# A change to a kernel

A Trainium2 kernel in raw Bass. Each change is traced through the code before it is run; then its result is given, and at the end why.

## The inputs

The reference program's inputs, by name, type and shape:

~~~text
dense_ctx: float32 [1024, 16]
ids: int32 [1024, 39]
tbl_0: float32 [12500, 16]
tbl_1: float32 [125000, 16]
tbl_2: float32 [1250, 16]
tbl_3: float32 [1250, 16]
tbl_4: float32 [125000, 16]
tbl_5: float32 [1250, 16]
tbl_6: float32 [1000, 16]
tbl_7: float32 [12500, 16]
tbl_8: float32 [12500, 16]
tbl_9: float32 [1000, 16]
tbl_10: float32 [1250, 16]
tbl_11: float32 [12500, 16]
tbl_12: float32 [1250, 16]
tbl_13: float32 [12500, 16]
tbl_14: float32 [125000, 16]
tbl_15: float32 [1250, 16]
tbl_16: float32 [12500, 16]
tbl_17: float32 [12500, 16]
tbl_18: float32 [1000, 16]
tbl_19: float32 [1000, 16]
tbl_20: float32 [1000, 16]
tbl_21: float32 [125000, 16]
tbl_22: float32 [1250, 16]
tbl_23: float32 [1000, 16]
tbl_24: float32 [12500, 16]
tbl_25: float32 [125000, 16]
tbl_26: float32 [1000, 16]
tbl_27: float32 [12500, 16]
tbl_28: float32 [125000, 16]
tbl_29: float32 [1250, 16]
tbl_30: float32 [1250, 16]
tbl_31: float32 [125000, 16]
tbl_32: float32 [1000, 16]
tbl_33: float32 [12500, 16]
tbl_34: float32 [125000, 16]
tbl_35: float32 [1250, 16]
tbl_36: float32 [1250, 16]
tbl_37: float32 [1000, 16]
tbl_38: float32 [1000, 16]
W_top1: float32 [272, 512]
b_top1: float32 [512]
W_top2: float32 [512, 256]
b_top2: float32 [256]
W_top3: float32 [256, 1]
L0_rec_w0: float32 [39, 39, 128]
L0_rec_w1: float32 [39, 64, 128]
L0_rec_w2: float32 [39, 64, 128]
L0_rec_b0: float32 [128]
L0_rec_b1: float32 [128]
L0_rec_b2: float32 [128]
~~~

## The kernel

This version passes the check below.

~~~python
from contextlib import ExitStack
import numpy as np
import concourse.bass as bass
from concourse import mybir
BATCH, FIELDS, DIM, DENSE = 1024, 39, 16, 16
SIZE = 128
HALF = SIZE // 2
HID1, HID2 = 512, 256
ST = 128
SAMPLE_TILES = BATCH // ST
COLS = 512
CT = ST * DIM // COLS
COLUMN_TILES = SAMPLE_TILES * CT
PARTS = 3
STACK = PARTS * FIELDS
DISTANCES = (FIELDS - 1) // 2
PAIR_BLOCKS = 3
PAIR_ROWS = PAIR_BLOCKS * FIELDS
PAIR_CHUNKS = -(-(DISTANCES + 1) // PAIR_BLOCKS)
PAIR_TAIL = (DISTANCES + 1 - PAIR_BLOCKS * (PAIR_CHUNKS - 1)) * FIELDS
ROWS = FIELDS * HALF
CHUNKS = -(-ROWS // 128)
TAIL = ROWS - 128 * (CHUNKS - 1)
GROUP = 4
GROUPS = CHUNKS // GROUP
SPLIT = {1: (1, 2, 3, 4), 2: (1, 2, 3)}
WHOLE = {la: tuple(g for g in range(GROUPS) if g not in SPLIT[la]) for la in (1, 2)}
GPSIMD_LOW = (2, 1)
LOW_BY_VECTOR = {la: tuple(g for g in SPLIT[la] if (la, g) != GPSIMD_LOW) for la in (1, 2)}
PAIR_GROUPS = ((0, 4), (4, PAIR_CHUNKS))
BC_ITEMS = CHUNKS // 2
RING = 4
SPLIT_RING = 2
WORK = [(la, g) for la in (1, 2) for g in range(GROUPS)]
SPLIT_WORK = [x for x in WORK if x[1] in SPLIT[x[0]]]
PER_TILE = {0: len(PAIR_GROUPS), 1: GROUPS, 2: GROUPS}
FIRST_ITEMS = -(-PAIR_CHUNKS // 2)
GATHERS = FIELDS // (CT - 1)
EARLY = 30
assert CT * len(WORK) % RING == 0 and CT * len(SPLIT_WORK) % SPLIT_RING == 0
def buffer_of(work, ring, k, what):
    return (len(work) * k + work.index(what)) % ring
def user_before(work, ring, k, what):
    tile, n = divmod(len(work) * k + work.index(what) - ring, len(work))
    return tile, work[n]
def selections():
    out = [("parts", 0, 0), ("left", 0, 0)] + [("right", 0, i) for i in range(FIRST_ITEMS)]
    out += [("rows", 0, i) for i in range(BC_ITEMS)] + [("left", 1, 0), ("parts", 0, 1)]
    for j in range(COLUMN_TILES):
        here = [("left", j + 2, 0)] + [("rows", j + 1, i) for i in range(BC_ITEMS)]
        out += [x for x in here if 0 <= x[1] < COLUMN_TILES]
        if j > 0 and j % 2 and j // CT + 1 < SAMPLE_TILES:
            out.append(("parts", j // CT + 1, j % CT // 2))
    return out
SELECTIONS = selections()
def build(nc, dense, ids, tables, w0_fwd, w0_rev, w1, w2, w_top1, w_top2, columns, select, select_right, identity, out):
    f32, f32r, bf16, i32 = mybir.dt.float32, mybir.dt.float32r, mybir.dt.bfloat16, mybir.dt.int32
    ACT, ALU = mybir.ActivationFunctionType, mybir.AluOpType
    with ExitStack() as ctx:
        def sb(name, shape, dt=f32):
            return ctx.enter_context(nc.sbuf_tensor(name, shape, dt))
        def ps(name, shape):
            return ctx.enter_context(nc.psum_tensor(name, shape, f32))
        def sem(name):
            return ctx.enter_context(nc.semaphore(name))
        select_sb = sb("select_sb", [STACK, 1 + CHUNKS, 128], bf16)
        identity_sb = sb("identity_sb", [128, 128], bf16)
        w0_sb = sb("w0_sb", [PAIR_ROWS, PAIR_CHUNKS, SIZE])
        w_whole = {la: sb(f"w{la}_whole", [128, len(WHOLE[la]) * GROUP, SIZE]) for la in (1, 2)}
        w_high = {la: sb(f"w{la}_high", [128, len(SPLIT[la]) * GROUP, SIZE], f32r) for la in (1, 2)}
        w_low = {la: sb(f"w{la}_low", [128, len(SPLIT[la]) * GROUP, SIZE], f32r) for la in (1, 2)}
        columns_sb = sb("columns_sb", [128, 3 + HID1 // 128 + 2 * (HID2 // 128)])
        bias_sb = columns_sb[:, 0:3]
        bias_top1_sb = columns_sb[:, 3:3 + HID1 // 128]
        bias_top2_sb = columns_sb[:, 3 + HID1 // 128:3 + HID1 // 128 + HID2 // 128]
        top3_sb = columns_sb[:, 3 + HID1 // 128 + HID2 // 128:]
        top1_sb = sb("top1_sb", [128, 2, HID1])
        top1_dense_sb = sb("top1_dense_sb", [DENSE, HID1])
        top2_sb = sb("top2_sb", [128, HID1 // 128, HID2])
        index_sb = sb("index_sb", [ST, FIELDS], i32)
        rows_sb = sb("rows_sb", [ST, FIELDS, DIM])
        rest_sb = sb("rest_sb", [ST, DIM, FIELDS])
        parts_sb = sb("parts_sb", [ST, DIM, PARTS, FIELDS], bf16)
        stacked = sb("stacked", [STACK, CT, COLS], bf16)
        pair_ops = sb("pair_ops", [128, 1 + PAIR_CHUNKS, COLS])
        x0_rows = sb("x0_rows", [128, CHUNKS, COLS])
        products = sb("products", [128, RING, GROUP, COLS])
        prod_high = sb("prod_high", [128, SPLIT_RING, GROUP, COLS], f32r)
        prod_low = sb("prod_low", [128, SPLIT_RING, GROUP, COLS], f32r)
        direct01 = sb("direct01", [128, 2, COLS])
        direct2 = sb("direct2", [128, 2, COLS])
        running = sb("running", [128, 2, ST])
        features = sb("features", [128, 2, ST])
        dense_sb = sb("dense_sb", [DENSE, ST])
        hidden1 = sb("hidden1", [128, HID1 // 128, ST])
        hidden2 = sb("hidden2", [128, HID2 // 128, ST])
        y_sb = sb("y_sb", [1, BATCH])
        z_ps = ps("z_ps", [128, 3, COLS])
        sel_ps = ps("sel_ps", [128, 2, 2, COLS])
        top_ps = ps("top_ps", [128, COLS])
        s_index = sem("index_loaded")
        s_const = sem("consts_loaded")
        s_w0 = sem("w0_loaded")
        s_wstage = sem("split_weights_loaded")
        s_wwhole = sem("whole_weights_loaded")
        s_top = sem("top_weights_loaded")
        s_bias = sem("biases_loaded")
        s_dense = sem("dense_loaded")
        s_stored = sem("y_stored")
        s_gathered_first = [sem("first_rows_gathered"), sem("rest_of_first_rows_gathered")]
        s_gathered = sem("rows_gathered")
        s_part_early = sem("early_parts_ready")
        s_rest_early = sem("early_rests_ready")
        s_part = sem("parts_ready")
        s_rest = sem("rests_ready")
        s_transposed = sem("parts_transposed")
        s_stacked = sem("stacked_ready")
        s_left_made = sem("left_side_selected")
        s_left = sem("left_side_ready")
        s_bc_made = sem("x0_rows_selected")
        s_bc_ready = sem("x0_rows_ready")
        s_first_made = sem("first_right_sides_selected")
        s_first = sem("first_products_ready")
        s_right = [sem(f"right_sides{g}_copied") for g in range(len(PAIR_GROUPS))]
        s_prod = {la: sem(f"products{la}_ready") for la in (0, 1, 2)}
        s_high = {la: sem(f"high{la}_ready") for la in (1, 2)}
        s_low = {la: sem(f"low{la}_ready") for la in (1, 2)}
        s_low_gpsimd = sem("low_ready_from_gpsimd")
        s_used = {la: sem(f"high{la}_used") for la in (1, 2)}
        s_mm = {la: sem(f"group{la}_contracted") for la in (0, 1, 2)}
        s_z = {la: sem(f"z{la}_taken") for la in (0, 1, 2)}
        s_wprep = sem("weights_prepared")
        s_sum = sem("sum_steps")
        s_h1 = sem("hidden1_contracted")
        s_h1r = sem("hidden1_ready")
        s_h2 = sem("hidden2_contracted")
        s_h2r = sem("hidden2_ready")
        s_y = sem("y_contracted")
        s_yr = sem("y_ready")
        def count(per_tile, u, k, more):
            return u * (CT * per_tile) + (per_tile * k + more)
        def number(u):
            return isinstance(u, int)
        def real(u, k):
            return not number(u) or 0 <= CT * u + k < COLUMN_TILES
        def selection_buffer(kind, u, k, i):
            per = 1 if kind == "parts" else CT
            at = 0 if number(u) else 1
            n = SELECTIONS.index((kind, per * at + k, i))
            if n < 2:
                return n % 2, None, 0
            before, tile, item = SELECTIONS[n - 2]
            if before == "parts":
                return n % 2, s_stacked, u * 2 + (2 * (tile - at) + item + 1)
            tile -= CT * at
            if before == "right":
                return n % 2, s_first, item + 1
            if before == "left":
                return n % 2, s_left, count(1, u, tile, 1)
            return n % 2, s_bc_ready, count(BC_ITEMS, u, tile, item + 1)
        def low_made(u, k, layer, g):
            if (layer, g) == GPSIMD_LOW:
                return s_low_gpsimd, count(1, u, k, 1)
            return s_low[layer], count(len(LOW_BY_VECTOR[layer]), u, k, LOW_BY_VECTOR[layer].index(g) + 1)
        def low_operands(k, layer, g):
            buffer = buffer_of(SPLIT_WORK, SPLIT_RING, k, (layer, g))
            return (prod_low[:, buffer, :, :], products[:, buffer_of(WORK, RING, k, (layer, g)), :, :],
                    prod_high[:, buffer, :, :].bitcast(f32), ALU.subtract)
        def wait(eng, s, value):
            if not isinstance(value, int) or value > 0:
                eng.wait_ge(s, value)
        select_right_sb = products[0:STACK, RING - 1, :, :].rearrange("p g c -> p (g c)").bitcast(bf16)[:, 0:PAIR_CHUNKS * 128].rearrange("p (c m) -> p c m", m=128)
        n_prep = 2 + 4
        n_stage = sum(len(SPLIT[la]) + 2 * (GROUPS - 1 in SPLIT[la]) for la in (1, 2))
        n_whole = sum(len(WHOLE[la]) + 2 * (GROUPS - 1 in WHOLE[la]) for la in (1, 2))
        block = ctx.enter_context(nc.Block())
        @block.sync
        def _(sp):
            ids_v = ids.rearrange("(t p) f -> t p f", p=ST)
            dense_v = dense.rearrange("c (t p) -> t c p", p=ST)
            def rights(u, k):
                if not real(u, k):
                    return
                if number(u) and CT * u + k == 1:
                    sp.wait_ge(s_left, 2)
                    sp.wait_ge(s_mm[0], PER_TILE[0])
                else:
                    sp.wait_ge(s_z[0], count(3, u, k - 1, 1))
                for g, (a, b) in enumerate(PAIR_GROUPS):
                    for c in range(a, b):
                        for n in range(PAIR_BLOCKS):
                            block = PAIR_BLOCKS * c + n
                            if block <= DISTANCES:
                                j = (block + 1) % (DISTANCES + 1)
                                sp.dma_start(pair_ops[FIELDS * n:FIELDS * (n + 1), 1 + c, :],
                                             pair_ops[j:j + FIELDS, 0, :]).then_inc(s_right[g], 16)
            def load_index(t):
                sp.dma_start(index_sb[:, :], ids_v[t, :, :]).then_inc(s_index, 16)
            load_index(0)
            sp.dma_start(identity_sb[:, :], identity).then_inc(s_const, 16)
            sp.dma_start(select_sb[:, :, :], select).then_inc(s_const, 16)
            sp.dma_start(select_right_sb, select_right).then_inc(s_const, 16)
            full = PAIR_CHUNKS - 1
            sp.dma_start(w0_sb[:, 0:full, :], w0_fwd[0:full * PAIR_ROWS, :].rearrange("(c p) s -> p c s", p=PAIR_ROWS)).then_inc(s_w0, 16)
            sp.dma_start(w0_sb[0:PAIR_TAIL, full, :], w0_fwd[full * PAIR_ROWS:, :]).then_inc(s_w0, 16)
            rev = products[:, 0, :, :].rearrange("p g c -> p (g c)").rearrange("p (c s) -> p c s", s=SIZE)
            sp.dma_start(rev[0:PAIR_ROWS, 0:full, :], w0_rev[0:full * PAIR_ROWS, :].rearrange("(c p) s -> p c s", p=PAIR_ROWS)).then_inc(s_w0, 16)
            sp.dma_start(rev[0:FIELDS, full, :], w0_rev[full * PAIR_ROWS:, :]).then_inc(s_w0, 16)
            sp.dma_start(columns_sb[:, :], columns).then_inc(s_bias, 16)
            for n, (layer, w) in enumerate(((1, w1), (2, w2))):
                stage = products[:, 1 + n, :, :].rearrange("p g c -> p (g c)").rearrange("p (c s) -> p c s", s=SIZE)
                for groups, dst, done in ((SPLIT[layer], stage, s_wstage), (WHOLE[layer], w_whole[layer], s_wwhole)):
                    for i, g in enumerate(groups):
                        have = GROUP if g < GROUPS - 1 else GROUP - 1
                        row = g * GROUP * 128
                        sp.dma_start(dst[:, i * GROUP:i * GROUP + have, :],
                                     w[row:row + 128 * have, :].rearrange("(c p) s -> p c s", p=128)).then_inc(done, 16)
                        if have < GROUP:
                            for p in (0, HALF):
                                sp.dma_start(dst[p:p + TAIL, i * GROUP + have, :], w[row + 128 * have:, :]).then_inc(done, 16)
            sp.wait_ge(s_gathered_first[0], 16 * EARLY)
            sp.wait_ge(s_gathered_first[1], 16 * (FIELDS - EARLY))
            load_index(1)
            sp.dma_start(top1_sb[0:HALF, 0, :], w_top1[HALF:SIZE, :]).then_inc(s_top, 16)
            sp.dma_start(top1_sb[HALF:SIZE, 0, :], w_top1[0:HALF, :]).then_inc(s_top, 16)
            sp.dma_start(top1_sb[:, 1, :], w_top1[SIZE:2 * SIZE, :]).then_inc(s_top, 16)
            sp.dma_start(top1_dense_sb[:, :], w_top1[2 * SIZE:, :]).then_inc(s_top, 16)
            sp.dma_start(top2_sb[:, :, :], w_top2.rearrange("(m p) n -> p m n", p=128)).then_inc(s_top, 16)
            for k in (1, 2):
                rights(0, k)
            with sp.Fori(0, SAMPLE_TILES - 1) as u:
                for k in range(1, CT + 1):
                    rights(u, k + 2)
                    if k == 1:
                        load_index(u + 2)
                        sp.dma_start(dense_sb[:, :], dense_v[u, :, :]).then_inc(s_dense, 16)
            rights(0, COLUMN_TILES - 1)
            sp.wait_ge(s_h1, SAMPLE_TILES - 1)
            sp.dma_start(dense_sb[:, :], dense_v[SAMPLE_TILES - 1, :, :]).then_inc(s_dense, 16)
            sp.wait_ge(s_yr, SAMPLE_TILES)
            sp.dma_start(out.rearrange("b one -> one b"), y_sb[:, :]).then_inc(s_stored, 16)
            sp.wait_ge(s_stored, 16)
        @block.gpsimd
        def _(pool):
            def gather(fields, done):
                for f in fields:
                    nc.gpsimd.indirect_dma_start(
                        out=rows_sb[:, f, :], out_offset=None, in_=tables[f],
                        in_offset=bass.IndirectOffsetOnAxis(ap=index_sb[:, f:f + 1], axis=0),
                    ).then_inc(done, 16)
            def rest(t, n):
                pool.wait_ge(s_part, t * PARTS + n + 1)
                src = rest_sb[:, :, :] if n else rows_sb[:, :, :].rearrange("p f d -> p d f")
                nc.gpsimd.tensor_tensor(rest_sb[:, :, :], src, parts_sb[:, :, n, :], ALU.subtract).then_inc(s_rest, 1)
            def sums(u, k):
                q = k % CT
                for n, direct in enumerate((direct01, direct2)):
                    if n == 0:
                        pool.wait_ge(s_z[0], count(3, u, k, 3))
                        pool.wait_ge(s_z[1], count(3, u, k, 3))
                    else:
                        pool.wait_ge(s_z[2], count(1, u, k, 1))
                    src = direct[:, k % 2, :]
                    half, whole, run = src[:, 0:COLS // 2], src[:, 0:ST], running[:, n, :]
                    nc.gpsimd.tensor_tensor(half, half, src[:, COLS // 2:COLS], ALU.add).then_inc(s_sum, 1)
                    pool.wait_ge(s_sum, count(6, u, k, 3 * n + 1))
                    if q == 0:
                        nc.gpsimd.tensor_tensor(run, whole, half[:, ST:2 * ST], ALU.add).then_inc(s_sum, 2)
                        continue
                    nc.gpsimd.tensor_tensor(whole, whole, half[:, ST:2 * ST], ALU.add).then_inc(s_sum, 1)
                    pool.wait_ge(s_sum, count(6, u, k, 3 * n + 2))
                    if q < CT - 1:
                        nc.gpsimd.tensor_tensor(run, run, whole, ALU.add).then_inc(s_sum, 1)
                    else:
                        nc.gpsimd.tensor_tensor(features[:, n, :], run, whole, ALU.add).then_inc(s_sum, 1)
            def pair_products(u, k):
                if not real(u, k):
                    return
                for g, (a, b) in enumerate(PAIR_GROUPS):
                    blocks = min(PAIR_BLOCKS * b, DISTANCES + 1) - PAIR_BLOCKS * a
                    pool.wait_ge(s_right[g], count(16 * blocks, u, k, 0))
                    left = pair_ops[0:PAIR_ROWS, 0:1, :].broadcast_to([PAIR_ROWS, b - a, COLS])
                    right = pair_ops[0:PAIR_ROWS, 1 + a:1 + b, :]
                    nc.gpsimd.tensor_tensor(right, left, right, ALU.mult).then_inc(s_prod[0], 1)
            def low(u, k):
                layer, g = GPSIMD_LOW
                tile, (la, gb) = user_before(SPLIT_WORK, SPLIT_RING, k, GPSIMD_LOW)
                wait(pool, s_mm[la], count(GROUPS, u, tile, gb + 1))
                pool.wait_ge(s_high[layer], count(len(SPLIT[layer]), u, k, SPLIT[layer].index(g) + 1))
                nc.gpsimd.tensor_tensor(*low_operands(k, layer, g)).then_inc(s_low_gpsimd, 1)
            pool.wait_ge(s_index, 16)
            gather(range(EARLY), s_gathered_first[0])
            gather(range(EARLY, FIELDS), s_gathered_first[1])
            pool.wait_ge(s_index, 2 * 16)
            pool.wait_ge(s_part, PARTS)
            gather(range(2 * GATHERS), s_gathered)
            pair_products(0, 1)
            gather(range(2 * GATHERS, FIELDS), s_gathered)
            low(0, 0)
            with pool.Fori(0, SAMPLE_TILES - 1) as u:
                for k in range(1, CT + 1):
                    pair_products(u, k + 1)
                    if k == 1:
                        rest(u + 1, 0)
                    sums(u, k - 1)
                    if k == 1:
                        rest(u + 1, 1)
                        pool.wait_ge(s_index, (u + 3) * 16)
                        pool.wait_ge(s_part, (u + 2) * PARTS)
                    else:
                        gather(range((k - 2) * GATHERS, (k - 1) * GATHERS), s_gathered)
                    low(u, k)
            for k in range(COLUMN_TILES - CT + 1, COLUMN_TILES):
                pair_products(0, k + 1)
                sums(0, k - 1)
                low(0, k)
            sums(0, COLUMN_TILES - 1)
            pool.wait_ge(s_gathered, 16 * FIELDS * SAMPLE_TILES)
        @block.tensor
        def _(pe):
            def transposes(u, t, h):
                buffer, taken, value = selection_buffer("parts", u, t, h)
                pe.wait_ge(s_part, (u + t) * PARTS + PARTS)
                if taken is not None:
                    pe.wait_ge(taken, value)
                dst = sel_ps[:, buffer, 0, :].bitcast(bf16)
                for d in range(DIM // 2):
                    last = nc.tensor.transpose(
                        dst[0:STACK, d * ST:(d + 1) * ST],
                        parts_sb[:, h * (DIM // 2) + d, :, :].rearrange("p s f -> p (s f)"), identity_sb[:, :])
                last.then_inc(s_transposed, 1)
            def select_left(u, k):
                if not real(u, k):
                    return
                buffer, taken, value = selection_buffer("left", u, k, 0)
                if taken is not None:
                    pe.wait_ge(taken, value)
                if k % 2 == 0:
                    pe.wait_ge(s_stacked, u * 2 + (k // 2 + 1))
                nc.tensor.matmul(sel_ps[:, buffer, 0, :], select_sb[:, 0, :], stacked[:, k % CT, :],
                                 start=True, stop=True).then_inc(s_left_made, 1)
            def select_rows(u, k, i):
                if not real(u, k):
                    return
                buffer, taken, value = selection_buffer("rows", u, k, i)
                pe.wait_ge(taken, value)
                for n in range(2):
                    last = nc.tensor.matmul(sel_ps[:, buffer, n, :], select_sb[:, 1 + 2 * i + n, :],
                                            stacked[:, k % CT, :], start=True, stop=True)
                last.then_inc(s_bc_made, 1)
            def contract(u, k, layer, g, parts=("high", "low")):
                if not real(u, k):
                    return
                z = z_ps[:, layer, :]
                if g == 0:
                    wait(pe, s_z[layer], count({0: 3, 1: 3, 2: 1}[layer], u, k, 0))
                    if layer < 2:
                        wait(pe, s_prod[layer + 1], count(GROUPS, u, k, 0))
                if layer == 0:
                    if number(u) and CT * u + k == 0:
                        pe.wait_ge(s_first, -(-PAIR_GROUPS[g][1] // 2))
                    else:
                        pe.wait_ge(s_prod[0], count(PER_TILE[0], u, k - 1, g + 1))
                    for c in range(*PAIR_GROUPS[g]):
                        rows = PAIR_ROWS if c < PAIR_CHUNKS - 1 else PAIR_TAIL
                        last = nc.tensor.matmul(z, w0_sb[0:rows, c, :], pair_ops[0:rows, 1 + c, :],
                                                start=(c == 0), stop=(c == PAIR_CHUNKS - 1))
                elif g in WHOLE[layer]:
                    buffer = buffer_of(WORK, RING, k, (layer, g))
                    pe.wait_ge(s_prod[layer], count(GROUPS, u, k, g + 1))
                    for n in range(GROUP):
                        c = GROUP * g + n
                        rows = 128 if c < CHUNKS - 1 else TAIL
                        last = nc.tensor.matmul(z, w_whole[layer][0:rows, WHOLE[layer].index(g) * GROUP + n, :],
                                                products[0:rows, buffer, n, :],
                                                start=(c == 0), stop=(c == CHUNKS - 1))
                else:
                    i = SPLIT[layer].index(g)
                    buffer = buffer_of(SPLIT_WORK, SPLIT_RING, k, (layer, g))
                    rows = [128 if GROUP * g + n < CHUNKS - 1 else TAIL for n in range(GROUP)]
                    if "high" in parts:
                        pe.wait_ge(s_high[layer], count(len(SPLIT[layer]), u, k, i + 1))
                        for n, p in enumerate(rows):
                            c = i * GROUP + n
                            high = prod_high[0:p, buffer, n, :]
                            nc.tensor.matmul(z, w_high[layer][0:p, c, :], high, start=(g == 0 and n == 0), stop=False)
                            last = nc.tensor.matmul(z, w_low[layer][0:p, c, :], high, start=False, stop=False)
                        last.then_inc(s_used[layer], 1)
                    if "low" not in parts:
                        return
                    pe.wait_ge(*low_made(u, k, layer, g))
                    for n, p in enumerate(rows):
                        last = nc.tensor.matmul(z, w_high[layer][0:p, i * GROUP + n, :], prod_low[0:p, buffer, n, :],
                                                start=False, stop=(g == GROUPS - 1 and n == GROUP - 1))
                last.then_inc(s_mm[layer], 1)
            def mlp1(t, halves=(0, 1)):
                if 0 in halves:
                    pe.wait_ge(s_sum, t * (6 * CT) + (6 * CT - 3))
                    pe.wait_ge(s_dense, t * 16 + 16)
                    for m in range(HID1 // 128):
                        cols = slice(m * 128, (m + 1) * 128)
                        nc.tensor.matmul(top_ps[:, cols], top1_sb[:, 0, cols], features[:, 0, :], start=(m == 0), stop=False)
                        nc.tensor.matmul(top_ps[:, cols], top1_dense_sb[:, cols], dense_sb[:, :], start=False, stop=False)
                if 1 in halves:
                    pe.wait_ge(s_sum, t * (6 * CT) + 6 * CT)
                    for m in range(HID1 // 128):
                        cols = slice(m * 128, (m + 1) * 128)
                        last = nc.tensor.matmul(top_ps[:, cols], top1_sb[:, 1, cols], features[:, 1, :], start=False, stop=(m == HID1 // 128 - 1))
                    last.then_inc(s_h1, 1)
            def mlp2(t):
                pe.wait_ge(s_h1r, t * (HID1 // 128) + HID1 // 128)
                for m in range(HID2 // 128):
                    cols = slice(m * 128, (m + 1) * 128)
                    for c in range(HID1 // 128):
                        last = nc.tensor.matmul(top_ps[:, cols], top2_sb[:, c, cols], hidden1[:, c, :],
                                                start=(c == 0), stop=(c == HID1 // 128 - 1))
                last.then_inc(s_h2, 1)
            def mlp3(t):
                pe.wait_ge(s_h2r, t * (HID2 // 128) + HID2 // 128)
                for c in range(HID2 // 128):
                    last = nc.tensor.matmul(top_ps[0:1, 0:ST], top3_sb[:, c:c + 1], hidden2[:, c, :],
                                            start=(c == 0), stop=(c == HID2 // 128 - 1))
                last.then_inc(s_y, 1)
            def mlp(u, k, layer):
                if k % CT == 0 and k > 0:
                    layer(u + (k // CT - 1))
            def period(u, k):
                for g in range(GROUPS):
                    contract(u, k, 1, g)
                select_left(u, k + 2)
                select_rows(u, k + 1, 0)
                contract(u, k + 1, 0, 0)
                select_rows(u, k + 1, 1)
                contract(u, k, 2, 0)
                select_rows(u, k + 1, 2)
                select_rows(u, k + 1, 3)
                mlp(u, k, mlp1)
                contract(u, k, 2, 1, ("high",))
                contract(u, k + 1, 0, 1)
                select_rows(u, k + 1, 4)
                contract(u, k, 2, 1, ("low",))
                select_rows(u, k + 1, 5)
                mlp(u, k, mlp2)
                contract(u, k, 2, 2)
                if number(u) and CT * u + k == COLUMN_TILES - 1:
                    mlp1(SAMPLE_TILES - 1, (0,))
                select_rows(u, k + 1, 6)
                select_rows(u, k + 1, 7)
                contract(u, k, 2, 3)
                select_rows(u, k + 1, 8)
                mlp(u, k, mlp3)
                contract(u, k, 2, 4)
                select_rows(u, k + 1, 9)
                if k > 0 and k % 2 and k // CT + 1 < SAMPLE_TILES:
                    transposes(u, k // CT + 1, k % CT // 2)
            def select_first(i):
                buffer, taken, value = selection_buffer("right", 0, 0, i)
                pe.wait_ge(taken, value)
                for n, c in enumerate(range(2 * i, min(2 * i + 2, PAIR_CHUNKS))):
                    last = nc.tensor.matmul(sel_ps[:, buffer, n, :], select_right_sb[:, c, :], stacked[:, 0, :], start=True, stop=True)
                last.then_inc(s_first_made, 1)
            pe.wait_ge(s_const, 3 * 16)
            transposes(0, 0, 0)
            select_left(0, 0)
            for i in range(FIRST_ITEMS):
                select_first(i)
            pe.wait_ge(s_wprep, 2)
            select_rows(0, 0, 0)
            select_rows(0, 0, 1)
            contract(0, 0, 0, 0)
            contract(0, 0, 0, 1)
            for i in range(2, BC_ITEMS):
                select_rows(0, 0, i)
            select_left(0, 1)
            transposes(0, 0, 1)
            pe.wait_ge(s_wprep, n_prep)
            pe.wait_ge(s_wwhole, n_whole * 16)
            period(0, 0)
            pe.wait_ge(s_top, 5 * 16)
            with pe.Fori(0, SAMPLE_TILES - 1) as u:
                for k in range(1, CT + 1):
                    period(u, k)
            for k in range(COLUMN_TILES - CT + 1, COLUMN_TILES):
                period(0, k)
            mlp1(SAMPLE_TILES - 1, (1,))
            mlp2(SAMPLE_TILES - 1)
            mlp3(SAMPLE_TILES - 1)
        @block.vector
        def _(dve):
            def product(u, k, layer, g):
                tile, (la, gb) = user_before(WORK, RING, k, (layer, g))
                if gb in WHOLE[la]:
                    wait(dve, s_mm[la], count(GROUPS, u, tile, gb + 1))
                else:
                    wait(dve, *low_made(u, tile, la, gb))
                if layer == 1:
                    dve.wait_ge(s_bc_ready, count(BC_ITEMS, u, k, 2 * g + 2))
                if g == 0:
                    dve.wait_ge(s_z[layer - 1], count(3, u, k, 3))
                xk = z_ps[:, layer - 1:layer, :].broadcast_to([128, GROUP, COLS])
                nc.vector.tensor_tensor(products[:, buffer_of(WORK, RING, k, (layer, g)), :, :],
                                        x0_rows[:, GROUP * g:GROUP * (g + 1), :], xk, ALU.mult).then_inc(s_prod[layer], 1)
            def low(u, k, layer, g):
                tile, (la, gb) = user_before(SPLIT_WORK, SPLIT_RING, k, (layer, g))
                wait(dve, s_mm[la], count(GROUPS, u, tile, gb + 1))
                dve.wait_ge(s_high[layer], count(len(SPLIT[layer]), u, k, SPLIT[layer].index(g) + 1))
                nc.vector.tensor_tensor(*low_operands(k, layer, g)).then_inc(s_low[layer], 1)
            def period(u, k):
                for g in (0, 1, 2):
                    product(u, k, 1, g)
                low(u, k, 1, 1)
                low(u, k, 1, 2)
                product(u, k, 1, 3)
                product(u, k, 1, 4)
                low(u, k, 1, 3)
                low(u, k, 1, 4)
                for g in range(GROUPS):
                    product(u, k, 2, g)
                low(u, k, 2, 2)
                low(u, k, 2, 3)
            def split_first(fields, gathered, value, part_done, rest_done):
                dve.wait_ge(gathered, value)
                for n in range(PARTS):
                    src = rows_sb[:, fields, :].rearrange("p f d -> p d f") if n == 0 else rest_sb[:, :, fields]
                    if n > 0:
                        dve.wait_ge(rest_done, n)
                    nc.vector.tensor_copy(parts_sb[:, :, n, fields], src).then_inc(part_done, 1)
                    if n < PARTS - 1:
                        dve.wait_ge(part_done, n + 1)
                        nc.vector.tensor_tensor(rest_sb[:, :, fields], src, parts_sb[:, :, n, fields], ALU.subtract).then_inc(rest_done, 1)
            full = PAIR_CHUNKS - 1
            rev = products[:, 0, :, :].rearrange("p g c -> p (g c)").rearrange("p (c s) -> p c s", s=SIZE)
            dve.wait_ge(s_w0, 4 * 16)
            nc.vector.tensor_tensor(w0_sb[:, 0:full, :], w0_sb[:, 0:full, :], rev[0:PAIR_ROWS, 0:full, :], ALU.add).then_inc(s_wprep, 1)
            nc.vector.tensor_tensor(w0_sb[0:FIELDS, full, :], w0_sb[0:FIELDS, full, :], rev[0:FIELDS, full, :], ALU.add).then_inc(s_wprep, 1)
            dve.wait_ge(s_wstage, n_stage * 16)
            for n, layer in enumerate((1, 2)):
                stage = products[:, 1 + n, :, :].rearrange("p g c -> p (g c)").rearrange("p (c s) -> p c s", s=SIZE)[:, 0:len(SPLIT[layer]) * GROUP, :]
                nc.vector.tensor_copy(w_high[layer][:, :, :], stage).then_inc(s_wprep, 1)
                dve.wait_ge(s_wprep, 2 + 2 * n + 1)
                nc.vector.tensor_tensor(w_low[layer][:, :, :], stage, w_high[layer][:, :, :].bitcast(f32), ALU.subtract).then_inc(s_wprep, 1)
            dve.wait_ge(s_wprep, n_prep)
            split_first(slice(0, EARLY), s_gathered_first[0], 16 * EARLY, s_part_early, s_rest_early)
            split_first(slice(EARLY, FIELDS), s_gathered_first[1], 16 * (FIELDS - EARLY), s_part, s_rest)
            for i in range(FIRST_ITEMS):
                n = min(2, PAIR_CHUNKS - 2 * i)
                buffer, _, _ = selection_buffer("right", 0, 0, i)
                dve.wait_ge(s_left, 1)
                dve.wait_ge(s_first_made, i + 1)
                nc.vector.tensor_tensor(pair_ops[0:PAIR_ROWS, 1 + 2 * i:1 + 2 * i + n, :], sel_ps[0:PAIR_ROWS, buffer, 0:n, :],
                                        pair_ops[0:PAIR_ROWS, 0:1, :].broadcast_to([PAIR_ROWS, n, COLS]), ALU.mult).then_inc(s_first, 1)
            period(0, 0)
            with dve.Fori(0, SAMPLE_TILES - 1) as u:
                for k in range(1, CT + 1):
                    period(u, k)
            for k in range(COLUMN_TILES - CT + 1, COLUMN_TILES):
                period(0, k)
        @block.scalar
        def _(act):
            def part(t, n):
                if n == 0:
                    act.wait_ge(s_gathered, t * (16 * FIELDS))
                    act.wait_ge(s_transposed, t * 2)
                    src = rows_sb[:, :, :].rearrange("p f d -> p d f")
                else:
                    act.wait_ge(s_rest, t * (PARTS - 1) + n)
                    src = rest_sb[:, :, :]
                nc.scalar.activation(parts_sb[:, :, n, :], src, ACT.Copy).then_inc(s_part, 1)
            def take_transposed(u, t, h):
                buffer, _, _ = selection_buffer("parts", u, t, h)
                act.wait_ge(s_transposed, (u + t) * 2 + h + 1)
                nc.scalar.activation(stacked[:, 2 * h:2 * h + 2, :].rearrange("p q c -> p (q c)"),
                                     sel_ps[:, buffer, 0, :].bitcast(bf16)[0:STACK, :], ACT.Copy).then_inc(s_stacked, 1)
            def take_left(u, k):
                if not real(u, k):
                    return
                buffer, _, _ = selection_buffer("left", u, k, 0)
                act.wait_ge(s_left_made, count(1, u, k, 1))
                if number(u) and CT * u + k == 1:
                    act.wait_ge(s_first, FIRST_ITEMS)
                else:
                    wait(act, s_prod[0], count(PER_TILE[0], u, k - 1, 0))
                nc.scalar.activation(pair_ops[:, 0, :], sel_ps[:, buffer, 0, :], ACT.Copy).then_inc(s_left, 1)
            def take_rows(u, k, i):
                if not real(u, k):
                    return
                buffer, _, _ = selection_buffer("rows", u, k, i)
                act.wait_ge(s_bc_made, count(BC_ITEMS, u, k, i + 1))
                if i % 2 == 0:
                    wait(act, s_prod[2], count(GROUPS, u, k - 1, i // 2 + 1))
                nc.scalar.activation(x0_rows[:, 2 * i:2 * i + 2, :], sel_ps[:, buffer, :, :], ACT.Copy).then_inc(s_bc_ready, 1)
            def high(u, k, layer, g):
                tile, (la, gb) = user_before(SPLIT_WORK, SPLIT_RING, k, (layer, g))
                wait(act, s_used[la], count(len(SPLIT[la]), u, tile, SPLIT[la].index(gb) + 1))
                if (la, gb) == GPSIMD_LOW:
                    wait(act, *low_made(u, tile, la, gb))
                act.wait_ge(s_prod[layer], count(GROUPS, u, k, g + 1))
                nc.scalar.activation(prod_high[:, buffer_of(SPLIT_WORK, SPLIT_RING, k, (layer, g)), :, :],
                                     products[:, buffer_of(WORK, RING, k, (layer, g)), :, :], ACT.Copy).then_inc(s_high[layer], 1)
            def relu(dst, src, bias, done):
                nc.scalar.activation(dst, src, ACT.Relu, bias=bias).then_inc(done, 1)
            def take_z(u, k, layer):
                if not real(u, k):
                    return
                act.wait_ge(s_mm[layer], count(PER_TILE[layer], u, k, PER_TILE[layer]))
                z, bias = z_ps[:, layer, :], bias_sb[:, layer:layer + 1]
                summed = k - 2 if number(u) or k >= 2 else k - 1
                if layer < 2:
                    dst = direct01[HALF:SIZE, k % 2, :] if layer == 0 else direct01[0:HALF, k % 2, :]
                    wait(act, s_sum, count(6, u, summed, 3))
                    relu(dst, z[HALF:SIZE, :], bias[HALF:SIZE, :], s_z[layer])
                    act.wait_ge(s_z[layer], count(3, u, k, 1))
                    relu(z[HALF:SIZE, :], z[0:HALF, :], bias[0:HALF, :], s_z[layer])
                    act.wait_ge(s_z[layer], count(3, u, k, 2))
                    relu(z[0:HALF, :], z[0:HALF, :], bias[0:HALF, :], s_z[layer])
                else:
                    if number(u) or k > 0:
                        wait(act, s_sum, count(6, u, summed, 6))
                    else:
                        act.wait_ge(s_sum, count(6, u, 0, 3))
                    relu(direct2[:, k % 2, :], z, bias, s_z[2])
            def mlp_relu1(t):
                act.wait_ge(s_h1, t + 1)
                for m in range(HID1 // 128):
                    relu(hidden1[:, m, :], top_ps[:, m * 128:(m + 1) * 128], bias_top1_sb[:, m:m + 1], s_h1r)
            def mlp_relu2(t):
                act.wait_ge(s_h2, t + 1)
                for m in range(HID2 // 128):
                    relu(hidden2[:, m, :], top_ps[:, m * 128:(m + 1) * 128], bias_top2_sb[:, m:m + 1], s_h2r)
            def mlp_out(t):
                act.wait_ge(s_y, t + 1)
                nc.scalar.activation(y_sb[:, bass.ds(t * ST, ST)], top_ps[0:1, 0:ST], ACT.Copy).then_inc(s_yr, 1)
            def mlp(u, k, step):
                if k % CT == 0 and k > 0:
                    step(u + (k // CT - 1))
            def next_part(u, k, n):
                if k > 0 and k % CT == 1 and k // CT + 1 < SAMPLE_TILES:
                    part(u + (k // CT + 1), n)
            def period(u, k):
                high(u, k, 1, 1)
                high(u, k, 1, 2)
                next_part(u, k, 0)
                if k > 0:
                    take_rows(u, k, 9)
                    if k - 1 > 0 and (k - 1) % 2 and (k - 1) // CT + 1 < SAMPLE_TILES:
                        take_transposed(u, (k - 1) // CT + 1, (k - 1) % CT // 2)
                    take_z(u, k - 1, 2)
                high(u, k, 1, 3)
                high(u, k, 1, 4)
                next_part(u, k, 1)
                take_left(u, k + 2)
                take_z(u, k, 1)
                take_rows(u, k + 1, 0)
                take_rows(u, k + 1, 1)
                high(u, k, 2, 1)
                next_part(u, k, 2)
                take_rows(u, k + 1, 2)
                take_rows(u, k + 1, 3)
                mlp(u, k, mlp_relu1)
                take_z(u, k + 1, 0)
                high(u, k, 2, 2)
                take_rows(u, k + 1, 4)
                high(u, k, 2, 3)
                mlp(u, k, mlp_relu2)
                for i in (5, 6, 7):
                    take_rows(u, k + 1, i)
                mlp(u, k, mlp_out)
                take_rows(u, k + 1, 8)
            act.wait_ge(s_bias, 16)
            take_transposed(0, 0, 0)
            take_left(0, 0)
            take_rows(0, 0, 0)
            take_rows(0, 0, 1)
            take_z(0, 0, 0)
            for i in range(2, BC_ITEMS):
                take_rows(0, 0, i)
            take_left(0, 1)
            take_transposed(0, 0, 1)
            period(0, 0)
            with act.Fori(0, SAMPLE_TILES - 1) as u:
                for k in range(1, CT + 1):
                    period(u, k)
            for k in range(COLUMN_TILES - CT + 1, COLUMN_TILES):
                period(0, k)
            take_z(0, COLUMN_TILES - 1, 2)
            mlp_relu1(SAMPLE_TILES - 1)
            mlp_relu2(SAMPLE_TILES - 1)
            mlp_out(SAMPLE_TILES - 1)
def pair_order():
    h = np.tile(np.arange(FIELDS), DISTANCES + 1)
    j = np.repeat(np.append(np.arange(1, DISTANCES + 1), 0), FIELDS)
    return h, (h + j) % FIELDS
def selection(want):
    return (np.arange(STACK)[:, None, None] % FIELDS == want[None]).astype(np.float32)
def wanted_rows():
    want = np.full((1 + CHUNKS, 128), -1)
    want[0, :PAIR_ROWS] = np.tile(np.arange(FIELDS), PAIR_BLOCKS)
    want[1:] = np.minimum(np.arange(CHUNKS * 128) // HALF, FIELDS - 1).reshape(CHUNKS, 128)
    return want
def wanted_right():
    want = np.full((PAIR_CHUNKS, 128), -1)
    right = np.append(pair_order()[1], np.full(PAIR_ROWS * PAIR_CHUNKS - (DISTANCES + 1) * FIELDS, -1))
    want[:, :PAIR_ROWS] = right.reshape(PAIR_CHUNKS, PAIR_ROWS)
    return want
def kernel(**inputs):
    import ml_dtypes
    import concourse.bacc as bacc
    from concourse.bass_utils import run_bass_kernel_spmd
    a = {name: np.ascontiguousarray(x) for name, x in inputs.items()}
    left, right = pair_order()
    w0 = a["L0_rec_w0"]
    arrays = {
        "dense": np.ascontiguousarray(a["dense_ctx"].T),
        "ids": np.concatenate([a["ids"], np.zeros((ST, FIELDS), a["ids"].dtype)]),
        "w0_fwd": w0[left, right],
        "w0_rev": w0[right, left][:DISTANCES * FIELDS],
        "w1": a["L0_rec_w1"].reshape(ROWS, SIZE),
        "w2": a["L0_rec_w2"].reshape(ROWS, SIZE),
        "w_top1": a["W_top1"], "w_top2": a["W_top2"],
        "columns": np.concatenate([a[n].reshape(-1, 128) for n in ("L0_rec_b0", "L0_rec_b1", "L0_rec_b2", "b_top1", "b_top2", "W_top3")]).T,
        "select": selection(wanted_rows()).astype(ml_dtypes.bfloat16),
        "select_right": selection(wanted_right()).astype(ml_dtypes.bfloat16),
        "identity": np.eye(128, dtype=ml_dtypes.bfloat16),
    }
    for f in range(FIELDS):
        arrays[f"tbl_{f}"] = a[f"tbl_{f}"]
    arrays = {f"in_{name}": np.ascontiguousarray(x) for name, x in arrays.items()}
    nc = bacc.Bacc("TRN2", target_bir_lowering=False, num_devices=1)
    ap = {name[3:]: nc.dram_tensor(name, x.shape, mybir.dt.from_np(x.dtype), kind="ExternalInput").ap()
          for name, x in arrays.items()}
    out = nc.dram_tensor("out_y", (BATCH, 1), mybir.dt.float32, kind="ExternalOutput").ap()
    build(nc, tables=[ap.pop(f"tbl_{f}") for f in range(FIELDS)], out=out, **ap)
    r = run_bass_kernel_spmd(nc, [arrays], core_ids=[0])
    return r.results[0]["out_y"]
~~~

## The check

Each version is built for the chip and then run in the instruction-level simulator with its race detector on. The run must end, and the outputs must be finite and agree with the reference within bounds. A version can fail by a data race, a semaphore race, a deadlock, NaN or inf, wrong values, a read of memory that it has not written, or a refusal by the build. The simulator fills memory that was never written with NaN and refuses most reads of bytes that still belong to an earlier tile. The race detector takes semaphore waits and drains, with what follows from them, as order. Queue order serves between TensorE's matmuls and transposes, except in the row-tile case below; on another engine it does not order a compute instruction's write after an earlier compute instruction's read, whatever the distance. It also counts as data races, when nothing orders them, two engines on one PSUM bank and 32-partition quadrant, reads included; two matmuls from different row tiles of one tiling mode into one bank and quadrant; and two Pool instructions in which different Q7 cores both read or both write the same 16 partitions, the cores being counted from each operand's start partition. A wait on an engine's compute instruction covers its earlier compute instructions. Most reads of SBUF or PSUM bytes last written under another tensor's name are refused, padding included.

## Change 1, to the kernel above

~~~diff
--- before.py
+++ after.py
@@ -25,8 +25,9 @@
 GROUPS = CHUNKS // GROUP
 SPLIT = {1: (1, 2, 3, 4), 2: (1, 2, 3)}
 WHOLE = {la: tuple(g for g in range(GROUPS) if g not in SPLIT[la]) for la in (1, 2)}
-GPSIMD_LOW = (2, 1)
+GPSIMD_LOW = (2, 3)
 LOW_BY_VECTOR = {la: tuple(g for g in SPLIT[la] if (la, g) != GPSIMD_LOW) for la in (1, 2)}
+ORDER = {1: (0, 1, 2, 3, 4), 2: (0, 1, 2, 4, 3)}
 PAIR_GROUPS = ((0, 4), (4, PAIR_CHUNKS))
 BC_ITEMS = CHUNKS // 2
 RING = 4
@@ -285,7 +286,7 @@
             def low(u, k):
                 layer, g = GPSIMD_LOW
                 tile, (la, gb) = user_before(SPLIT_WORK, SPLIT_RING, k, GPSIMD_LOW)
-                wait(pool, s_mm[la], count(GROUPS, u, tile, gb + 1))
+                wait(pool, s_mm[la], count(GROUPS, u, tile, ORDER[la].index(gb) + 1))
                 pool.wait_ge(s_high[layer], count(len(SPLIT[layer]), u, k, SPLIT[layer].index(g) + 1))
                 nc.gpsimd.tensor_tensor(*low_operands(k, layer, g)).then_inc(s_low_gpsimd, 1)
             pool.wait_ge(s_index, 16)
@@ -305,11 +306,12 @@
                     sums(u, k - 1)
                     if k == 1:
                         rest(u + 1, 1)
-                        pool.wait_ge(s_index, (u + 3) * 16)
-                        pool.wait_ge(s_part, (u + 2) * PARTS)
                     else:
                         gather(range((k - 2) * GATHERS, (k - 1) * GATHERS), s_gathered)
                     low(u, k)
+                    if k == 1:
+                        pool.wait_ge(s_index, (u + 3) * 16)
+                        pool.wait_ge(s_part, (u + 2) * PARTS)
             for k in range(COLUMN_TILES - CT + 1, COLUMN_TILES):
                 pair_products(0, k + 1)
                 sums(0, k - 1)
@@ -373,7 +375,7 @@
                         rows = 128 if c < CHUNKS - 1 else TAIL
                         last = nc.tensor.matmul(z, w_whole[layer][0:rows, WHOLE[layer].index(g) * GROUP + n, :],
                                                 products[0:rows, buffer, n, :],
-                                                start=(c == 0), stop=(c == CHUNKS - 1))
+                                                start=(c == 0), stop=(g == ORDER[layer][-1] and n == GROUP - 1))
                 else:
                     i = SPLIT[layer].index(g)
                     buffer = buffer_of(SPLIT_WORK, SPLIT_RING, k, (layer, g))
@@ -391,7 +393,7 @@
                     pe.wait_ge(*low_made(u, k, layer, g))
                     for n, p in enumerate(rows):
                         last = nc.tensor.matmul(z, w_high[layer][0:p, i * GROUP + n, :], prod_low[0:p, buffer, n, :],
-                                                start=False, stop=(g == GROUPS - 1 and n == GROUP - 1))
+                                                start=False, stop=(g == ORDER[layer][-1] and n == GROUP - 1))
                 last.then_inc(s_mm[layer], 1)
             def mlp1(t, halves=(0, 1)):
                 if 0 in halves:
@@ -425,34 +427,36 @@
                 if k % CT == 0 and k > 0:
                     layer(u + (k // CT - 1))
             def period(u, k):
-                for g in range(GROUPS):
+                contract(u, k, 1, 0)
+                contract(u, k, 1, 1)
+                if k - 1 > 0 and (k - 1) % 2 and (k - 1) // CT + 1 < SAMPLE_TILES:
+                    transposes(u, (k - 1) // CT + 1, (k - 1) % CT // 2)
+                for g in (2, 3, 4):
                     contract(u, k, 1, g)
                 select_left(u, k + 2)
                 select_rows(u, k + 1, 0)
                 contract(u, k + 1, 0, 0)
                 select_rows(u, k + 1, 1)
+                contract(u, k + 1, 0, 1)
                 contract(u, k, 2, 0)
                 select_rows(u, k + 1, 2)
+                contract(u, k, 2, 1)
                 select_rows(u, k + 1, 3)
                 mlp(u, k, mlp1)
-                contract(u, k, 2, 1, ("high",))
-                contract(u, k + 1, 0, 1)
+                contract(u, k, 2, 2)
                 select_rows(u, k + 1, 4)
-                contract(u, k, 2, 1, ("low",))
                 select_rows(u, k + 1, 5)
                 mlp(u, k, mlp2)
-                contract(u, k, 2, 2)
+                contract(u, k, 2, 3, ("high",))
+                select_rows(u, k + 1, 6)
                 if number(u) and CT * u + k == COLUMN_TILES - 1:
                     mlp1(SAMPLE_TILES - 1, (0,))
-                select_rows(u, k + 1, 6)
                 select_rows(u, k + 1, 7)
-                contract(u, k, 2, 3)
+                contract(u, k, 2, 4)
                 select_rows(u, k + 1, 8)
+                contract(u, k, 2, 3, ("low",))
                 mlp(u, k, mlp3)
-                contract(u, k, 2, 4)
                 select_rows(u, k + 1, 9)
-                if k > 0 and k % 2 and k // CT + 1 < SAMPLE_TILES:
-                    transposes(u, k // CT + 1, k % CT // 2)
             def select_first(i):
                 buffer, taken, value = selection_buffer("right", 0, 0, i)
                 pe.wait_ge(taken, value)
@@ -490,7 +494,7 @@
             def product(u, k, layer, g):
                 tile, (la, gb) = user_before(WORK, RING, k, (layer, g))
                 if gb in WHOLE[la]:
-                    wait(dve, s_mm[la], count(GROUPS, u, tile, gb + 1))
+                    wait(dve, s_mm[la], count(GROUPS, u, tile, ORDER[la].index(gb) + 1))
                 else:
                     wait(dve, *low_made(u, tile, la, gb))
                 if layer == 1:
@@ -502,22 +506,23 @@
                                         x0_rows[:, GROUP * g:GROUP * (g + 1), :], xk, ALU.mult).then_inc(s_prod[layer], 1)
             def low(u, k, layer, g):
                 tile, (la, gb) = user_before(SPLIT_WORK, SPLIT_RING, k, (layer, g))
-                wait(dve, s_mm[la], count(GROUPS, u, tile, gb + 1))
+                wait(dve, s_mm[la], count(GROUPS, u, tile, ORDER[la].index(gb) + 1))
                 dve.wait_ge(s_high[layer], count(len(SPLIT[layer]), u, k, SPLIT[layer].index(g) + 1))
                 nc.vector.tensor_tensor(*low_operands(k, layer, g)).then_inc(s_low[layer], 1)
             def period(u, k):
-                for g in (0, 1, 2):
+                for g in (0, 1, 2, 3):
                     product(u, k, 1, g)
                 low(u, k, 1, 1)
+                product(u, k, 1, 4)
                 low(u, k, 1, 2)
-                product(u, k, 1, 3)
-                product(u, k, 1, 4)
                 low(u, k, 1, 3)
                 low(u, k, 1, 4)
-                for g in range(GROUPS):
+                for g in (0, 1, 2):
                     product(u, k, 2, g)
+                low(u, k, 2, 1)
+                product(u, k, 2, 3)
                 low(u, k, 2, 2)
-                low(u, k, 2, 3)
+                product(u, k, 2, 4)
             def split_first(fields, gathered, value, part_done, rest_done):
                 dve.wait_ge(gathered, value)
                 for n in range(PARTS):
@@ -638,14 +643,16 @@
                     part(u + (k // CT + 1), n)
             def period(u, k):
                 high(u, k, 1, 1)
+                if k > 0:
+                    take_rows(u, k, 8)
                 high(u, k, 1, 2)
                 next_part(u, k, 0)
                 if k > 0:
                     take_rows(u, k, 9)
-                    if k - 1 > 0 and (k - 1) % 2 and (k - 1) // CT + 1 < SAMPLE_TILES:
-                        take_transposed(u, (k - 1) // CT + 1, (k - 1) % CT // 2)
                     take_z(u, k - 1, 2)
                 high(u, k, 1, 3)
+                if k - 1 > 0 and (k - 1) % 2 and (k - 1) // CT + 1 < SAMPLE_TILES:
+                    take_transposed(u, (k - 1) // CT + 1, (k - 1) % CT // 2)
                 high(u, k, 1, 4)
                 next_part(u, k, 1)
                 take_left(u, k + 2)
@@ -653,19 +660,19 @@
                 take_rows(u, k + 1, 0)
                 take_rows(u, k + 1, 1)
                 high(u, k, 2, 1)
+                take_rows(u, k + 1, 2)
+                high(u, k, 2, 2)
+                take_z(u, k + 1, 0)
+                take_rows(u, k + 1, 3)
                 next_part(u, k, 2)
-                take_rows(u, k + 1, 2)
-                take_rows(u, k + 1, 3)
+                high(u, k, 2, 3)
                 mlp(u, k, mlp_relu1)
-                take_z(u, k + 1, 0)
-                high(u, k, 2, 2)
                 take_rows(u, k + 1, 4)
-                high(u, k, 2, 3)
+                take_rows(u, k + 1, 5)
                 mlp(u, k, mlp_relu2)
-                for i in (5, 6, 7):
-                    take_rows(u, k + 1, i)
+                take_rows(u, k + 1, 6)
+                take_rows(u, k + 1, 7)
                 mlp(u, k, mlp_out)
-                take_rows(u, k + 1, 8)
             act.wait_ge(s_bias, 16)
             take_transposed(0, 0, 0)
             take_left(0, 0)
~~~

### Trace

1. Hunks in order:
- `GPSIMD_LOW` becomes (2, 3), so `LOW_BY_VECTOR[2]` = (1, 2). New `ORDER` gives layer 2's contraction order as 0, 1, 2, 4, 3.
- Pool `low`: the `s_mm` value goes through `ORDER`.
- Pool loop: the `s_index` and `s_part` waits move after `low(u, k)` at k = 1.
- `contract`: both `stop` flags use `ORDER[layer][-1]`.
- PE `period`: transposes move into the next period after contract (1,1). Layer 0 group 1 moves earlier. Layer 2 runs 0, 1, 2, 3 high, 4, 3 low.
- DVE `product` and `low`: `s_mm` values go through `ORDER`.
- DVE `period`: layer 1 is now products 0, 1, 2, 3, low 1, product 4, low 2, low 3, low 4. Layer 2 is products 0, 1, 2, low 1, product 3, low 2, product 4.
- ACT `period`: `take_rows(8)`, `take_transposed`, `take_z(k+1, 0)`, the row takes and the highs move.

2. Counts. The groups increment `s_mm[2]` in the order 0, 1, 2, 4, 3, so group 4 is met at 5k+4 and group 3 at 5k+5, which `ORDER[la].index(gb) + 1` gives. `s_used[2]` still rises 1, 2, 3. `s_prod` rises 0 to 4 in both layers, `s_low[2]` rises for 1 then 2, and `s_high` keeps its order. At k = 0 a predecessor in tile -1 gives a value of at most 0, and `wait` skips it. The counters agree.

3. Accumulation flags. Layer 2 starts at g = 0, n = 0, and stops on the last low matmul of group 3. Layer 1's last group remains 4. Group 4 of layer 2 now falls between 3 high and 3 low, in the same z bank and with no new `start`, so the sum is unchanged in kind.

4. Transposes. In the loop `k - 1` is 0..3, so they run at k = 2 (h = 0) and k = 4 (h = 1). `SELECTIONS` puts parts after rows 9 of tile j+1 and before left j+3, and PE still issues them so. The wait on `s_part` is met by `next_part(u, 1, 2)` one period earlier. At k = 2, h = 0 rewrites stacked slots 0 and 1, whose tiles 4u and 4u+1 have already been selected. `take_transposed` waits on `s_transposed`, which covers those PE reads. In the epilogue k = 29 gives 28 // 4 + 1 = 8, so none runs. Prologue k = 0 gives -1, none.

5. Can the moved Pool waits let a gather overwrite `rows_sb` early? The gather of k = 2 still follows `pool.wait_ge(s_part, (u + 2) * PARTS)`. Part 2 waited for both rests, so the readers are done. `low(u, 1)` now precedes these waits. It needs high (2,3), behind `next_part(…, 2)`, which needs `rest(u + 1, 1)`, issued before `low`. No cycle there.

6. Products ring (10k + index, mod 4). Predecessors are (1,0)←(2,1), (1,1)←(2,2), (1,2)←(2,3), (1,3)←(2,4), (1,4)←(1,0), (2,0)←(1,1), (2,1)←(1,2), (2,2)←(1,3), (2,3)←(1,4), (2,4)←(2,0). Split predecessors are waited through `low_made`, and a low implies its high; (2,3) uses `s_low_gpsimd`. Whole ones use `s_mm`. Each overwrite of `products` is covered.

7. Split ring (7k + index, mod 2). Predecessors are (1,1)←(2,2), (1,2)←(2,3), (1,3)←(1,1), (1,4)←(1,2), (2,1)←(1,3), (2,2)←(1,4), (2,3)←(2,1). `prod_high` has two readers: PE, and the low subtraction (`prod_high[...].bitcast(f32)` in `low_operands`). ACT `high` waits `s_used[la]` for PE, and `low_made` only `if (la, gb) == GPSIMD_LOW`. For a low on VectorE, the only wait that could cover the reader is `act.wait_ge(s_prod[layer], count(GROUPS, u, k, g + 1))`, provided that low precedes that product on DVE. Does it still?

8. Taking each:
- high (1,1), reader low (2,2) of k-1: product (1,1) of k comes later on DVE, covered.
- high (1,2), reader Pool: explicit wait, covered.
- high (2,1) and (2,2), readers low (1,3) and (1,4): both precede all layer 2 products.
- high (2,3), reader low (2,1): DVE issues `low(u, k, 2, 1)` and then `product(u, k, 2, 3)`, covered.
- high (1,3), reader low (1,1): product (1,3) is in `for g in (0, 1, 2, 3)`, before `low(u, k, 1, 1)`. Not covered.
- high (1,4), reader low (1,2): product (1,4) precedes `low(u, k, 1, 2)`. Not covered.

9. Does another path order high (1,3) after low (1,1)? Take k = 0. Buffer of (1,1) is 0 and of (1,3) is 2 % 2 = 0. ACT waits `s_used[1]` ≥ 1 and `s_prod[1]` ≥ 4. `s_used[1]` = 1 is attached to the last high-part matmul of contract (1,1), issued before PE's `low_made` wait, so it says nothing of low (1,1). `s_prod[1]` = 4 is product (1,3), ahead of the low. Earlier in ACT's period 0 are only high (1,1) and (1,2), waiting on `s_prod[1]` 2 and 3. No path exists. Low (1,1) itself waits only `s_high[1]` ≥ 1, so ACT may write `prod_high[:, 0]` while VectorE reads it.

10. A middle trip, k = 2, adds `take_rows` 8 and 9 (PE work of the previous period), and `take_z(k - 1, 2)` (previous tile). `take_transposed` comes after high (1,3), and its transposes follow contract (1,1) on PE, too late to help. The pair stays unordered. For high (1,4), `s_used[1]` of (1,2) covers low (1,1) only, since PE passed that `low_made`; low (1,2) remains loose. The old order low 1, low 2, product 3, product 4 gave both orders. The engines are independent processors that order themselves by semaphores, as the Trainium skill's "Trainium Architecture — The Big Picture" states.

11. Could a hang come first? ACT rows 8 now follows high (1,1), needing product (1,1) with `s_bc_ready` 4 of that tile: already taken. Product (1,3) needs 8 of them, product (1,4) all 10, and ACT takes rows 9 after high (1,2), which of this tile's products needs only those up to (1,2). Contract (k+1, 0, 1) needs Pool's pair products of k+1, issued before the sums. MLP steps: relu1 follows high (2,3) and precedes rows 4, needed by PE only at select 6; relu2 follows rows 5. `mlp_out` follows rows 7, and PE reaches mlp3 needing only Pool's low and rows 6. No cycle found.

12. Weighing. Counts, flags, rings of `products`, transposes and liveness hold. The fault is the lost order between VectorE's low (1,1) read of `prod_high` and ScalarE's high (1,3) write, already in tile 0, repeated for (1,2)/(1,4). A detector working from waits should report it on the first period. The forecast is a data race in SBUF.

Verdict before the run: it fails with a data race (chance of passing: 4 in 100).

### Result

The version failed with a data race.

~~~text
RaceCondition: Single-core race (core 0)
WRITE(prod_high) without proper synchronization with prior op READ(prod_high) which is DVE instruction #25, but this WRITE is only synchronized with DVE instructions through #24.
Prior Instruction I-2542 : DVE TensorTensor wait:S[high1_ready]>=1 out=[dt.float32r@prod_low_set:[[4096, 128], [1, 2048]]] in=[dt.float32@products_set+2048:[[8192, 128], [1, 2048]], dt.float32@prod_high_set:[[4096, 128], [1, 2048]]] op=AluOpType.subtract  update:S[low1_ready]++1
Current Instruction I-3115 : ACT Activation wait:S[products1_ready]>=4 out=[dt.float32r@prod_high_set:[[4096, 128], [1, 2048]]] in=[dt.float32@products_set+6144:[[8192, 128], [1, 2048]], 0, 1, 0] func=ActivationFunctionType.Copy  update:S[high1_ready]++1
~~~

## Trying a fix

Steps 8 and 9 found this: the message's WRITE is `high` (1, 3), waiting `products1_ready` ≥ 4; its READ, DVE instruction #25, is `low` (1, 1). Each `high` must wait for its predecessor's `low_made`, which mends (1, 4) too and keeps the new VectorE order.

~~~diff
--- before.py
+++ after.py
@@ -598,6 +598,5 @@
                 tile, (la, gb) = user_before(SPLIT_WORK, SPLIT_RING, k, (layer, g))
                 wait(act, s_used[la], count(len(SPLIT[la]), u, tile, SPLIT[la].index(gb) + 1))
-                if (la, gb) == GPSIMD_LOW:
-                    wait(act, *low_made(u, tile, la, gb))
+                wait(act, *low_made(u, tile, la, gb))
                 act.wait_ge(s_prod[layer], count(GROUPS, u, k, g + 1))
                 nc.scalar.activation(prod_high[:, buffer_of(SPLIT_WORK, SPLIT_RING, k, (layer, g)), :, :],
~~~

ScalarE now waits `s_low[1]` for 4k+1 before high (1, 3) and 4k+2 before high (1, 4); the other highs were already ordered. Tile -1 values are at most 0 and skipped. Low (1, 1) needs high (1, 1) and rows up to 7; low (1, 2) needs high (1, 2) and rows 9, all taken earlier on ScalarE, so no cycle appears. The remaining risk is a second race from the moved transposes or row takes. Chance of passing: 88 in 100.

The patched version passed the check.

The run confirms the missing wait as the cause and found no second fault, race or hang; the patched version was not run on a chip. The patch cures the fault and keeps the change's order, giving up only the unsafe overlap of each low with the overwrite. "Each `high` must wait" is too broad: only (1, 3) and (1, 4) lacked the order, and the forecast itself says that the others had it. Both share the patched line.

## Why change 1 failed

The rule comes from the check, where waits are order, and from the Trainium skill's "Trainium Architecture — The Big Picture": engines run in parallel and synchronize only through semaphores. Before the change, both VectorE lows stood ahead of products (1,3) and (1,4), so the `s_prod[1]` waits covered them. On a chip the read can meet high (1,3)'s values, giving wrong low parts; not run.

The trace in hindsight. The forecast was right. Steps 8 and 9 decided it, and the run reported their pair in tile 0.

Step 11 has one false clause, "PE reaches mlp3 needing only Pool's low and rows 6". Before `mlp3`, PE also passes `contract(u, k, 2, 4)`, which waits for `s_prod[2]` at 5k+5. Product (2,4) waits on group (2,0) of the same tile, so no cycle arises. Step 7 is too broad in calling the `s_prod` wait the only one that could cover a VectorE low: before high (2,1) and high (2,2), ScalarE's `take_z(u, k, 1)` waits for all of `s_mm[1]`, and TensorE had waited for low (1,3) and low (1,4) by then. That path comes after high (1,3) and high (1,4), so the verdict stands.

The patched version keeps the new order and waits, which settles the doubts about hangs, the moved Pool waits, `ORDER` counts and transposes as far as this check goes.

To carry over. When a change moves a product ahead of a subtraction on one engine, list every reader of the ring buffer that the product's increment lets another engine overwrite, and check that some wait of the writer, direct or by way of another engine, covers each reader's own instruction, not just the one before it.
